# A change to a kernel

A Trainium2 kernel in raw Bass. Each change is traced through the code before it is run; then its result is given, and at the end why.

## The inputs

From the reference program:

~~~python
kernel_name = 'mk_sandwich_d2_jaxref_r8_c45b1c'
~~~

The reference program's inputs, by name, type and shape:

~~~text
L0_attn_X: float32 [2, 1024, 256]
L0_attn_Wq: float32 [256, 256]
L0_attn_bq: float32 [256]
L0_attn_Wk: float32 [256, 256]
L0_attn_bk: float32 [256]
L0_attn_Wv: float32 [256, 256]
L0_attn_bv: float32 [256]
L0_attn_Wo: float32 [256, 256]
L0_attn_bo: float32 [256]
L0_ffn_w_gate: int8 [256, 1024]
L0_ffn_w_up: int8 [256, 1024]
L0_ffn_w_down: int8 [1024, 256]
L0_ffn_s_gate: float32 [1024]
L0_ffn_s_up: float32 [1024]
L0_ffn_s_down: float32 [256]
L1_attn_W: float32 [256, 768]
L1_attn_b: float32 [768]
L1_ffn_w1: float32 [1024, 256]
L1_ffn_b1: float32 [1024]
L1_ffn_w2: float32 [256, 1024]
L1_ffn_b2: float32 [256]
~~~

## The kernel

This version passes the check below. Parts that the changes do not touch are left out, as marked.

~~~python
from contextlib import ExitStack
import numpy as np
from concourse import mybir
F32 = mybir.dt.float32
F16 = mybir.dt.float16
BF16 = mybir.dt.bfloat16
I8 = mybir.dt.int8
ALU = mybir.AluOpType
ACT = mybir.ActivationFunctionType
AX_X = mybir.AxisListType.X
P = 128
HEADS = 16
QUAD = 4
BANK = 512
# ... lines 15 to 18 left out
QS = 16.0
FS = 1.0 / 16.0
BIG = 3.0e38
TWICE_QQ = float(np.array([QS * QS] * 2, np.float16).view(np.float32)[0])
class Tally:
    def __init__(self, sem, step=1):
        self.sem, self.step, self.count, self.value = sem, step, 0, {}
    def mark(self, *key):
        self.count += self.step
        self.value[key] = self.count
def sandwich(nc, x_in, wq, wk, wv, wo, bqk, bv, bo, wg, wu, wd, sg, su, sd, w2, b2qkv, w1t, b1, w2t, b2, out):
    B, S, D = x_in.shape
    TOK = B * S
    NT = TOK // P
    CH = BANK
    TC = CH // P
    NC = TOK // CH
    CB = S // CH
    KC = D // P
    DH = D // HEADS
    INTER = 4 * wg.shape[1]
    FB = INTER // P
    NQ = HEADS // QUAD
    NQUADS = B * NQ
    KT = S // P
    NST = 3
    assert D == KC * P and DH * 8 == P and QUAD * 32 == P and CB == 2 and NC == 4
    whole = ExitStack()
    with whole:
        def sem(name):
            return whole.enter_context(nc.semaphore(name))
        def sb(stack, name, shape, dt):
            return stack.enter_context(nc.sbuf_tensor(name, shape, dt))
# ... lines 52 to 86 left out
        den_scr = nc.dram_tensor("den_scratch", [NQUADS, QUAD, S], F32, kind="Internal")
        rec_scr = nc.dram_tensor("rec_scratch", [NQUADS, QUAD, S], F32, kind="Internal")
# ... lines 89 to 113 left out
        def ln_rows(dve, mv, stats, tiles):
            for i, t in enumerate(tiles):
# ... lines 116 to 121 left out
        VW = DH + 1
        assert (NQUADS - 1) % NST == 1
        LOADS = (((0, slice(0, 2 * DH)), (2 * DH, slice(0, DH))),
                 ((0, slice(2 * DH, 3 * DH)), (DH, slice(2 * DH, 4 * DH))))
        QK_ROWS, ROWS = 3 * DH, 3 * DH + 2
        HALF = P // 2
        stacks_of = {i: (sb(life, f"q_st{i}", [P, 2, S], F16), sb(life, f"k_st{i}", [P, 2, S], F16)) for i in (0, 2, 1)}
        q_st, k_st = ([stacks_of[i][n] for i in range(NST)] for n in range(2))
        v_aug = sb(life, "v_aug", [P, NT, HEADS * VW + 32 - VW], F32)
        behind = sb(life, "behind", [P, 4, P + HALF], BF16)
        pick = sb(life, "pick", [P, P + HALF], BF16)
        parts = sb(life, "parts", [P, 2, QUAD, KT, 4], F32)
        rowmax = sb(life, "rowmax", [P, 2, QUAD, KT], F32)
        max_scaled = sb(life, "max_scaled", [QUAD * KT, P], F32)
        max_hl = sb(life, "max_hl", [QUAD * KT, 2, 2, P], F16)
# ... lines 137 to 141 left out
        ps = pb(whole, "ps", [P, 8, BANK], F32)
        ph = ExitStack()
        w0_hi = sb(ph, "w0_hi", [P, KC, 3 * D], F16)
        w0_lo = sb(ph, "w0_lo", [P, KC, 3 * D], F16)
# ... lines 146 to 148 left out
        assert TOK == KC * INTER
        bqk_sb = sb(ph, "bqk_sb", [P, 4], F32)
        bqk16 = sb(ph, "bqk16", [P, 4], F32)
        bv_b = sb(ph, "bv_b", [P, D], F32)
        ones = sb(ph, "ones", [P, P], F32)
        wsum = sb(ph, "wsum", [P, 2], F32)
        stats0 = sb(ph, "stats0", [P, TC, 6], F32)
        mv0 = sb(ph, "mv0", [P, 2, TC, 2], F32)
        rstd0 = sb(ph, "rstd0", [P, 2, TC], F32)
        xt_hi0 = sb(ph, "xt_hi0", [P, 2, KC, CH], F16)
        xt_lo0 = sb(ph, "xt_lo0", [P, 2, KC, CH], F16)
        qk16 = sb(ph, "qk16", [P, 2, 4, KC, CH], F16)
# ... lines 161 to 174 left out
        qk_hi = sem("qk_hi")
        qk_lo = sem("qk_lo")
        v_made = sem("v_made")
        v_done = sem("v_done")
        wsum_done = sem("wsum_done")
        scales_made = sem("scales_made")
        thr_made = sem("thr_made")
        wl_lo_done = sem("wl_lo_done")
        wsum_all = sem("wsum_all")
        wl_hi_done = sem("wl_hi_done")
        i8_cast = sem("i8_cast")
# ... lines 186 to 192 stand in the diff
        ps_s = ps[:, 0:4, :].rearrange("p (a b) n -> p a b n", a=2)
        ps_m = ps[:, 4:7, :]
        ps_o = ps[:, 7, :]
        KINDS = [([(t, 0, 4)], (slice(t, t + 1), 0)) for t in range(TC, KT)]
        KINDS += [([(t, 0, 2), (t + TC, TC, 2)], (slice(t, KT, TC), 1)) for t in (3, 2)]
        KINDS += [([(t, t // 2 * 2 if t < TC else TC + (t - TC) // 2 * 2, 1) for t in (1, 3, 5, 7)], (slice(1, KT, 2), 2))]
        KINDS += [([(t, t, 1) for t in range(TC * d, TC * (d + 1))], (slice(TC * d, TC * (d + 1)), 3)) for d in range(2)]
        DIAGONAL = len(KINDS) - 2
# ... lines 201 to 216 stand in the diff
        max_full = sem("max_full")
        max_turned = sem("max_turned")
        max_split = sem("max_split")
        max_out = sem("max_out")
        max_rows_in = [sem(f"max_rows_in{i}") for i in range(2)]
        scores_made = sem("scores_made")
        exp_done = sem("exp_done")
        masked = sem("masked")
        pv_done = sem("pv_done")
        o_copied = sem("o_copied")
        den_out = sem("den_out")
        den_in = sem("den_in")
        rec_done = sem("rec_done")
        rec_out = sem("rec_out")
        rec_in = [sem(f"rec_in{i}") for i in range(2)]
        attn_done = sem("attn_done")
# ... lines 233 to 240 stand in the diff
        life.close()
        ph = whole
        NH, NA = 6, 4
        xt_hi = sb(ph, "xt_hi2", [P, 2, KC, CH], F16)
        xt_lo = sb(ph, "xt_lo2", [P, 2, KC, CH], F16)
        h_lo = sb(ph, "h_lo", [P, 2, FB, CH], F16)
        h_hi = sb(ph, "h_hi", [P, 2, FB, CH], F16)
        act_out = sb(ph, "act_out", [P, NA, CH], F32)
        h32 = sb(ph, "h32", [P, NH, CH], F32)
        qt = sb(ph, "qt", [P, KC, TOK], F32)
        kt32 = sb(ph, "kt32", [P, 2, CH], F32)
        sums = sb(ph, "sums", [P, 4, KC, NC], F32)
        tot = sb(ph, "tot", [P, B, 4, KC], F32)
        y_l = sb(ph, "y_l", [P, TC, D], F32)
        stats_l = sb(ph, "stats_l", [P, TC, 6], F32)
        mv_l = sb(ph, "mv_l", [P, TC, 2], F32)
        rstd_l = sb(ph, "rstd_l", [P, TC], F32)
        sq_junk = sb(ph, "sq_junk", [P, CH], BF16)
        kv_junk = sb(ph, "kv_junk", [P, CH], BF16)
# ... lines 260 to 262 left out
        for word in (
# ... lines 264 to 269 left out
                "GU:3.1 GU:3.2 TURN2:0 ADD1:1 GU:3.3 GU:3.4 GU:3.5 DOWN1:2.0 GU:3.6 LNS2:1 DOWN1:2.1 GU:3.7 DOWN1:2.2 "
                "DOWN1:2.3 LOW2:0 DOWN1:3.0 DOWN1:3.1 SCALE1:2 STAT1:2 ADD1:2 LNN2:1 LNS2:2 SCALE1:3 DOWN1:3.2 STAT1:3 "
                "QKV:0.0 LOW2:1 DOWN1:3.3 TURN2:1 KV:0 QKV:0.1 QKV:0.2 QKV:1.0 LNN2:2 ADD1:3 QKV:1.1 QKV:1.2 TURN2:2 "
                "LNS2:3 QKV:2.0 BACK:0 TURN2:3 KV:1 QKV:2.1 LOW2:2 LNN2:3 FACTOR:0 QKV:2.2 STAT2:0 LOW2:3 QKV:3.0 ADD2:0 "
                "KV:2 LNS3:0 STAT2:1 BACK:1 LNN3:0 ADD2:1 QKV:3.1 QKV:3.2 KV:3 LOW3:0 FACTOR:1 TURN3:0 LNS3:1 UP:0.0 "
                "STAT2:2 BACK:2 UP:0.1 UP:0.2 LNN3:1 ADD2:2 LNS3:2 LOW3:1 TURN3:1 UP:0.3 BACK:3 STAT2:3 UP:1.0 LNN3:2 "
                "UP:1.1 ADD2:3 UP:1.2 LNS3:3 TURN3:2 UP:1.3 DOWN3:0.0 DOWN3:0.1 DOWN3:0.2 LOW3:2 LNN3:3 STAT3:0 UP:2.0 "
                "DOWN3:0.3 UP:2.1 TURN3:3 ADD3:0 UP:2.2 UP:2.3 DOWN3:1.0 DOWN3:1.1 DOWN3:1.2 UP:3.0 DOWN3:1.3 UP:3.1 "
                "LOW3:3 DOWN3:2.0 STAT3:1 UP:3.2 UP:3.3 DOWN3:2.1 ADD3:1 DOWN3:2.2 DOWN3:2.3 DOWN3:3.0 STAT3:2 DOWN3:3.1 "
                "DOWN3:3.2 STAT3:3.0 DOWN3:3.3 ADD3:2 STAT3:3.1 STAT3:3.2 ADD3:3.0 ADD3:3.1 ADD3:3.2 ").split():
            kind, at = word.split(":")
# ... lines 281 to 287 stand in the diff
        TILED = ("WO", "DOWN1", "DOWN3")
        slot_use = {s[0:2]: n for n, s in enumerate(s for s in ORDER if s[0] in SLOTTED and s[2:] in ((), (0,)))}
        filled = {s[0:2]: n + 1 for n, s in enumerate(
            s for s in ORDER if s[0] in SLOTTED and s[2:] == ((TC - 1,) if s[0] in TILED else ()))}
        NPAIR = {"GU": FB, "QKV": 3, "UP": FB // 2}
        BLOCKED = [s for s in ORDER if s[0] in NPAIR]
        pair_use = {s: n for n, s in enumerate(BLOCKED)}
        def numbered(*kinds):
            return {s: n for n, s in enumerate(s for s in ORDER if s[0].rstrip("0123") in kinds)}
        PARTS = (slice(0, 2), slice(2, 3), slice(3, 4))
        outs, lns, turns = numbered("STAT"), numbered("LNN"), numbered("TURN")
        adds = {("STAT" + s[0][-1], *s[1:]): n + 1 for s, n in numbered("ADD").items()}
        def part_of(s):
            return slice(0, TC) if len(s) == 2 else PARTS[s[2]]
        LATE_ADDS = [s for s in ORDER if s[0] == "ADD3" and s[1] >= NC // 2]
        scaled = {("STAT3", *s[1:]): n + 1 for n, s in enumerate(LATE_ADDS)}
# ... lines 304 to 309 left out
        hidden = {key: m for m, key in enumerate(HIDDEN)}
        hiddens = {s: n for n, s in enumerate(dict.fromkeys(key[0:2] for key in HIDDEN))}
# ... lines 312 to 325 left out
        def with_lag(kind, lag):
            mine = [m for m, key in enumerate(HIDDEN) if key[0] == kind]
# ... lines 328 to 342 left out
        def high_half(engine, m):
# ... lines 344 to 347 left out
            nc.scalar.activation(h_hi[:, n % 2, HIDDEN[m][2], :], h32[:, m % NH, :], ACT.Copy).then_inc(hi_done, 1)
# ... lines 349 to 386 left out
            return slot_of(source)[:, i * D:(i + 1) * D]
        def pair_of(key):
            return ps_blk[pair_use[key] % 2]
        with nc.Block() as block:
            @block.sync
            def _(sp):
                def stacks(i, *which):
                    b, g = i // NQ, i % NQ
                    m = g * QUAD * DH // P
                    if i % NQ == m * P // (QUAD * DH):
# ... lines 397 to 403 stand in the diff
                    for w in which:
                        for r, part in LOADS[w]:
                            for f in range(2):
                                at, n = f * HALF + r, part.stop - part.start
                                sp.dma_start((q_st, k_st)[w][i % NST][at:at + n], rows[f, part])\
                                    .then_inc(stacks_in[i % NST], 16)
                def max_rows(i):
                    sp.wait_ge(max_split, i + 1)
                    for r in range(2):
                        sp.dma_start(q_st[i % NST][QK_ROWS + r:P:HALF].rearrange("f p (t n) -> f (p t) n", n=P),
                                     max_hl[:, i % 2, r, :]).then_inc(max_rows_in[i % 2], 16)
                def store_den(i):
                    sp.wait_ge(o_copied, CB * (i + 1))
                    sp.dma_start(den_scr[i], o_sb[DH:P:32, i % 2, :]).then_inc(den_out, 16)
                def load_den(i):
                    sp.wait_ge(den_out, 16 * (i + 1))
                    sp.dma_start(den[:, i % 2, :], den_scr[i].rearrange("h (a b) -> (h a) b", b=32)).then_inc(den_in, 16)
                def spread_den(i):
                    sp.wait_ge(rec_done, i + 1)
                    sp.dma_start(rec_scr[i].rearrange("h (a b) -> (h a) b", b=32), den[:, i % 2, :]).then_inc(rec_out, 16)
                    sp.wait_ge(rec_out, 16 * (i + 1))
                    if i >= 2:
                        sp.wait_ge(attn_done, i - 1)
                    for h in range(QUAD):
                        sp.dma_start(rec_b[32 * h:32 * h + 32, i % 2, :],
                                     rec_scr[i, h, :].partition_broadcast(32)).then_inc(rec_in[i % 2], 16)
                def gather(i):
                    sp.wait_ge(attn_done, i + 1)
                    b, g = divmod(i, NQ)
                    for h in range(QUAD):
                        k, row = divmod((QUAD * g + h) * DH, P)
                        sp.dma_start(attn[row:row + DH, k, b * S:(b + 1) * S], o_sb[32 * h:32 * h + DH, i % 2, :])\
                            .then_inc(attn_in[i % 2], 16)
                def load_x(c):
                    src = x_in.rearrange("b (n p) d -> p (b n) d", p=P)[:, TC * c:TC * (c + 1), :]
                    sp.dma_start(x[:, TC * c:TC * (c + 1), :], src).then_inc(x_loaded[c], 16)
                def store_qk(c, blocks):
                    for u in blocks:
                        m = u // 2
                        heads = scratch[m * P // DH:(m + 1) * P // DH, :, c * CH:(c + 1) * CH]
                        for a, made in ((2 * (u % 2), qk_hi), (2 * (u % 2) + 1, qk_lo)):
                            sp.wait_ge(made, 4 * c + u + 1)
                            sp.dma_start(heads[:, a * DH:(a + 1) * DH, :], qk16[:, c % 2, a, m, :]).then_inc(qk_stored[c][m], 16)
                for c in range(NC):
                    load_x(c)
                for n, (w, blocks) in enumerate(((w1t, KC), (w2t, FB))):
                    sp.dma_start(w12f[:, n, :].rearrange("p (k n) -> p k n", k=blocks),
                                 w.rearrange("(k p) n -> p k n", p=P)).then_inc(tern_loaded, 16)
                sp.dma_start(wlf[:], w2.rearrange("(k p) n -> p k n", p=P)).then_inc(wl_loaded, 16)
                for dst, src in ((sg_sb, sg), (su_sb, su), (b1_sb, b1), (bl_sb, b2qkv)):
                    sp.dma_start(dst[:], src).then_inc(small_loaded, 16)
                for dst, src in ((sd_b, sd), (b2_b, b2)):
                    sp.dma_start(dst[:], src.partition_broadcast(P)).then_inc(small_loaded, 16)
                sp.dma_start(wo_sb[:], wo.rearrange("(k p) n -> p k n", p=P)).then_inc(wo_loaded, 16)
                sp.dma_start(bo_b[:], bo.partition_broadcast(P)).then_inc(small_loaded, 16)
                sp.wait_ge(w0_done, 1)
                for n, w in enumerate((wg, wu, wd)):
                    sp.dma_start(i8_words[:, n, :].rearrange("p (k n) -> p k n", n=w.shape[1]),
# ... lines 462 to 471 left out
                for i in range(NQUADS):
                    if i >= 2:
                        gather(i - 2)
                    if i >= 1:
                        more = i + NST - 1 < NQUADS
                        store_den(i - 1)
                        if more:
                            stacks(i + NST - 1, 0)
                        load_den(i - 1)
                        if more:
                            stacks(i + NST - 1, 1)
                        spread_den(i - 1)
                    if i + 1 < NQUADS:
                        max_rows(i + 1)
                store_den(NQUADS - 1)
                gather(NQUADS - 2)
                load_den(NQUADS - 1)
                spread_den(NQUADS - 1)
                gather(NQUADS - 1)
                n = 0
                for s in ORDER:
                    if s[0] == "ADD3":
                        n += 1
                        sp.wait_ge(x_final, adds[("STAT3", *s[1:])])
                        tiles = slice(TC * s[1] + part_of(s).start, TC * s[1] + part_of(s).stop)
                        dst = out.rearrange("b (n p) d -> p (b n) d", p=P)[:, tiles, :]
                        sp.dma_start(dst, x[:, tiles, :]).then_inc(stored, 16)
                sp.wait_ge(stored, 16 * n)
            @block.tensor
            def _(pe):
                def take_slot(s):
                    n = slot_use[s[0:2]]
                    if n == 0:
                        pe.wait_ge(max_out, NQUADS)
                        pe.wait_ge(max_read, NQUADS * MAXES)
                    elif n == 3:
                        pe.wait_ge(o_copied, CB * NQUADS)
                    else:
                        pe.wait_ge(*freed[used[n - 1 if n <= 2 else n - 2]])
                    return slot_of(s)
                def take_pair(key):
# ... lines 513 to 519 stand in the diff
                    ps = take_pair(s)
                    for i, (terms, col) in enumerate(halves):
                        cols = slice(col * P, (col + 1) * P)
                        jobs = [(w, r, k) for k in range(KC) for w, r in terms]
                        for j, (w, r, k) in enumerate(jobs):
                            last = nc.tensor.matmul(ps[:, i, :], w[:, k, cols], r[:, par, k, :],
                                                    start=j == 0, stop=j == len(jobs) - 1)
                    last.then_inc(pair_made, 1)
                def project(s):
                    c, i = s[1:3]
                    if i == 0:
# ... lines 531 to 533 left out
                        for arrived in attn_in:
                            pe.wait_ge(arrived, 16 * QUAD * (NQ // 2) * (c // CB + 1))
                        take_slot(s)
                    rows = slice((TC * c + i) * P, (TC * c + i + 1) * P)
                    to = slot_of(s)[:, i * D:(i + 1) * D]
                    nc.tensor.matmul(to, add3[:], bias3[:, 0, :], start=True, stop=False)
                    for k in range(KC):
                        last = nc.tensor.matmul(to, attn[:, k, rows], wo_sb[:, k, :], start=False, stop=k == KC - 1)
                    if i == TC - 1:
                        last.then_inc(slot_made, 1)
                def stage(s):
# ... lines 545 to 547 left out
                    elif kind.startswith("TURN"):
                        ps = take_slot(s)
                        pe.wait_ge(xn_ready, turns[s] + 1)
                        for i in range(TC):
                            for k in range(KC):
                                last = nc.tensor.transpose(ps[:, k * CH + i * P:k * CH + (i + 1) * P],
# ... lines 554 to 565 left out
                    elif kind in ("DOWN1", "DOWN3"):
# ... lines 567 to 572 left out
                        to = tile_of((kind, c), i)
                        if kind == "DOWN3":
                            nc.tensor.matmul(to, add3[:], bias3[:, 1, :], start=True, stop=False)
                        for f in range(FB):
                            for h in (h_hi, h_lo):
                                last = nc.tensor.matmul(to, h[:, n % 2, f, i * P:(i + 1) * P], w[:, f, :],
# ... lines 579 to 592 left out
                def masks(out, half):
                    rows = slice(half * HALF, (half + 1) * HALF)
                    at = half * HALF
                    lower, upper = out[:], out.rearrange("p (b n) -> p b n", n=P)[:, :, HALF:]
                    return ((lower, pick[rows, HALF:HALF + P], behind[rows, :, at:at + P]),
                            (upper, pick[rows, 0:P], behind[rows, :, at:at + HALF]))
                def piece_pair(i, n):
                    pair, kind = PAIRS[n // 2]
                    if n == 0:
                        pe.wait_ge(stacks_in[i % NST], 16 * 8 * (i // NST + 1))
# ... lines 603 to 613 left out
                    jobs, at = [[], []], 0
# ... lines 615 to 617 left out
                    for t, first, count in blocks:
                        for half in range(2):
                            rows = slice(half * HALF, half * HALF + QK_ROWS)
                            jobs[half].append((outs[half][:, at:at + count * P], q_st[i % NST][rows, pair, t * P:(t + 1) * P],
                                               k_st[i % NST][rows, pair, first * P:(first + count) * P]))
                        at += count * P
                    apart = kind < DIAGONAL
                    for j in range(len(jobs[0])):
                        end = j == len(jobs[0]) - 1
                        for half in range(2):
                            if half and j == 0 and i * MAXES + n:
                                pe.wait_ge(max_read, i * MAXES + max(n - 1, 0))
                            last = nc.tensor.matmul(*jobs[half][j], start=apart or j == 0, stop=apart or end)
                            if end:
                                last.then_inc(max_made, 1)
                def turn_max(i):
# ... lines 634 to 675 stand in the diff
                    start, stop = issued[0], min(stop, NQUADS * MAXES)
                    issued[0] = max(start, stop)
                    for m in range(start, stop, 2):
                        i, k = divmod(m, MAXES)
                        piece_pair(i, k)
                        if k == 0 and i:
                            turn_max(i - 1)
                    if start < NQUADS * MAXES <= stop:
                        turn_max(NQUADS - 1)
                def turn(c):
                    pe.wait_ge(xn_done, c + 1)
# ... lines 687 to 694 left out
                def make_qk(c, u, between=0):
# ... lines 696 to 702 left out
                    cols = slice(D * (u % 2) + (u // 2) * P, D * (u % 2) + (u // 2 + 1) * P)
                    terms = [(w, r, k) for k in range(KC) for w, r in ((w0_hi, hi), (w0_hi, lo), (w0_lo, hi))]
                    for j, (w, r, k) in enumerate(terms):
# ... lines 706 to 709 left out
                def make_v(c, half, between=0):
# ... lines 711 to 713 left out
                    for i in range(2):
                        if i:
                            pieces(between)
                        rows = slice((2 * half + i) * P, (2 * half + i + 1) * P)
                        terms = [(r, w, k) for k in range(KC) for r, w in ((hi, w0_hi), (hi, w0_lo), (lo, w0_hi))]
                        for j, (r, w, k) in enumerate(terms):
                            last = nc.tensor.matmul(ps_v[:, i, :], r[:, k, rows], w[:, k, 2 * D:3 * D],
# ... lines 721 to 723 left out
                for c in range(CB + 1):
                    for u in range(4 if c < CB else 3):
# ... lines 726 to 739 left out
                pe.wait_ge(act_step, 2)
                pe.wait_ge(qk_t32, 4 * NC)
                nc.tensor.matmul(ps_w, ones[:], wsum[:], start=True, stop=True).then_inc(wsum_all, 1)
                pieces(MAXES + LEAD)
                def multiply(n):
                    product(*divmod(n, NU))
                    if n in EARLY_TILE:
                        stage(FIRST[EARLY_TILE[n]])
                    elif n == EARLY_TURN - LAG:
                        stage(FIRST[-2])
                for i in range(NQUADS):
# ... lines 751 to 757 stand in the diff
                            multiply(i * NU + at[step])
                        at[step] += 1
                for n in range(NQUADS * NU - LAG, NQUADS * NU):
                    multiply(n)
                for s in LATE:
                    stage(s)
            @block.scalar
            def _(act):
                sc = 1.0 / (XS * WS)
                def stage(s):
                    kind, c = s[0:2]
                    if kind.startswith("TURN"):
# ... lines 770 to 773 left out
                        nc.scalar.activation(xt_hi[:, turns[s] % 2].rearrange("p k n -> p (k n)"), slot_of(s),
                                             ACT.Copy).then_inc(turn_hi, 1)
                    elif kind == "GU":
                        f, m = s[2], hidden[s]
                        if m == 0:
                            act.wait_ge(pv_done, NU * NQUADS)
# ... lines 780 to 783 left out
                        nc.scalar.activation(act_out[:, m % NA, :], pair_of(s)[:, 0, :], ACT.Silu,
                                             scale=sg_sb[:, f:f + 1]).then_inc(silu_done, 1)
                    elif kind == "UP":
                        act.wait_ge(pair_made, pair_use[s] + 1)
                        for f in (2 * s[2], 2 * s[2] + 1):
# ... lines 789 to 791 left out
                            nc.scalar.activation(h32[:, m % NH, :], src, ACT.Gelu,
                                                 bias=b1_sb[:, f:f + 1], scale=1.0 / XS).then_inc(h32_done, 1)
                            if f == 0:
                                act.wait_ge(slot_made, down_made[n - 2])
                            nc.scalar.activation(h_hi[:, n % 2, f, :], src, ACT.Gelu,
                                                 bias=b1_sb[:, f:f + 1], scale=1.0 / XS).then_inc(hi_done, 1)
                    elif kind == "QKV" and s[2] < 2:
                        f = s[2]
                        act.wait_ge(pair_made, pair_use[s] + 1)
                        for i in range(2):
                            bias = bl_sb[:, 2 * f + i:2 * f + i + 1]
                            src = pair_of(s)[:, i, :]
                            if f == 0:
                                nc.scalar.activation(qt[:, i, c * CH:(c + 1) * CH], src, ACT.Identity, bias=bias, scale=sc)
                            else:
                                if c >= 1:
                                    act.wait_ge(kv_done, 2 * (c - 1) + i + 1)
                                nc.scalar.activation(kt32[:, i, :], src, ACT.Identity, bias=bias, scale=sc,
# ... lines 810 to 812 left out
                            nc.scalar.activation(sq_junk[:], src, ACT.Square, bias=bias, scale=sc,
                                                 accum_out=sums[:, f, i, c:c + 1]).then_inc(q_done, 1)
                    elif s in LATE_ADDS:
# ... lines 816 to 820 left out
                        for i in range(part_of(s).start, part_of(s).stop):
                            last = nc.scalar.activation(scaled_in(s)[:, i, :], tile_of(("DOWN3", c), i), ACT.Copy,
                                                        scale=rstd[:, i:i + 1])
                        last.then_inc(y_made, 1)
                    if kind in ("GU", "DOWN1"):
                        for m in HIGH.get(s, ()):
                            high_half(act, m)
                def scale_max(i):
                    act.wait_ge(max_turned, i + 1)
                    if i:
                        act.wait_ge(max_split, i)
                    nc.scalar.activation(max_scaled[:], ps_m[0:QUAD * KT, max_slot(i, MAXES), 0:P], ACT.Copy,
# ... lines 833 to 839 stand in the diff
                for n, w in enumerate((wq, wk, wv)):
                    act.dma_start(w0f[:, :, n * D:(n + 1) * D], w.rearrange("(k p) n -> p k n", p=P)).then_inc(qkv_w_loaded, 16)
                act.dma_start(bqk_sb[:], bqk).then_inc(bqk_loaded, 16)
                act.dma_start(bv_b[:], bv.partition_broadcast(P)).then_inc(bqk_loaded, 16)
                act.wait_ge(qkv_w_loaded, 48)
                nc.scalar.activation(w0_hi[:], w0f, ACT.Copy, scale=WS).then_inc(w0_hi_done, 1)
                def high(c):
                    act.wait_ge(turned, c + 1)
                    if c >= 2:
                        act.wait_ge(v_made, 2 * (c - 1))
                        act.wait_ge(qk_made, 4 * (c - 1))
                    nc.scalar.activation(xt_hi0[:, c % 2], ps_t, ACT.Copy).then_inc(xt_hi_done, 1)
                def weight_sum(i):
                    act.wait_ge(tern_loaded, 32)
                    then(act, "act", nc.scalar.activation(below[:], w12f[:, i, :], ACT.Abs, accum_out=wsum[:, i:i + 1]))
                def widen(n, dst):
                    act.wait_ge(i8_loaded, 48)
                    nc.scalar.activation(dst[:].rearrange("p a b -> p (a b)"), i8[:, n, :], ACT.Copy).then_inc(i8_cast, 1)
                high(0)
                act.wait_ge(bq_done, 1)
                for c in range(NC):
                    for u in range(4):
# ... lines 862 to 865 left out
                        nc.scalar.activation(t32[:, n % 2, :], ps_q[u % 2], ACT.Identity,
                                             bias=bqk16[:, 2 * a + m:2 * a + m + 1], scale=QS / (XS * WS)).then_inc(qk_t32, 1)
# ... lines 868 to 870 left out
                        nc.scalar.activation(qk16[:, c % 2, 2 * a, m, :], t32[:, n % 2, :], ACT.Copy).then_inc(qk_hi, 1)
# ... lines 872 to 877 left out
                        elif (c, u) == (3, 0):
                            act.wait_ge(wl_loaded, 16)
                            nc.scalar.activation(wl_hi[:], wlf[:], ACT.Copy, scale=WS).then_inc(wl_hi_done, 1)
# ... lines 881 to 884 left out
                widen(2, wd16)
                act.wait_ge(wsum_all, 1)
                nc.scalar.activation(thr[:, 0, :], ps_w, ACT.Copy, scale=1.0 / (D * INTER)).then_inc(wsum_done, 1)
                for c in range(2, NC):
                    for m in range(KC):
                        act.wait_ge(qk_stored[c][m], 16 * 4)
                copied = 0
                scale_max(0)
                for i in range(NQUADS):
                    for u in range(NU):
                        n = i * NU + u
# ... lines 896 to 910 stand in the diff
                act.wait_ge(scales_made, 3)
                nc.scalar.activation(table[:], sg_sb[:, 0:1], ACT.Silu)
                for s in LATE:
                    stage(s)
            @block.gpsimd
            def _(pool):
                def rstd(var, dst, scale, done):
                    then(pool, "pool", nc.gpsimd.tensor_scalar(dst, var, EPS, None, ALU.add))
                    last = nc.gpsimd.tensor_tensor(dst, dst, minus_half[:, 0:dst.shape[1]], ALU.pow)
                    if scale != 1.0:
                        then(pool, "pool", last)
                        last = nc.gpsimd.tensor_scalar(dst, dst, scale, None, ALU.mult)
                    last.then_inc(done, 1)
                def stage(s):
                    kind, c = s[0:2]
                    if kind == "NORM":
                        normalise(NQUADS - 1)
                    elif kind.startswith("STAT"):
# ... lines 929 to 932 left out
                        if kind != "STAT3" or s in scaled:
                            pool.wait_ge(out_rstd, outs[s] + 1)
                            tiles = slice(TC * c + part.start, TC * c + part.stop)
# ... lines 936 to 941 left out
                    elif kind == "FACTOR":
                        b = c
                        pool.wait_ge(q_done, 4 * CB * (b + 1))
                        pool.wait_ge(k_done, 2 * CB * (b + 1))
                        t = tot[:, b]
                        then(pool, "pool", nc.gpsimd.tensor_tensor(t[:, 0:3], sums[:, 0:3, :, CB * b], sums[:, 0:3, :, CB * b + 1],
# ... lines 948 to 952 left out
                        pool.wait_ge(kv_done, 2 * CB * (b + 1))
                        then(pool, "pool", nc.gpsimd.tensor_tensor(t[:, 3], sums[:, 3, :, CB * b], sums[:, 3, :, CB * b + 1], ALU.add))
                        then(pool, "pool", nc.gpsimd.tensor_tensor(t[:, 3], t[:, 3], t[:, 2], ALU.add))
                        nc.gpsimd.tensor_tensor(t[:, 3], t[:, 3], t[:, 1], ALU.mult).then_inc(factor_done, 1)
                    for m in LOW.get(s, ()):
                        n, f = hiddens[HIDDEN[m][0:2]], HIDDEN[m][2]
                        pool.wait_ge(hi_done, m + 1)
                        if n >= 2 and f == 0:
                            pool.wait_ge(slot_made, down_made[n - 2])
                        nc.gpsimd.tensor_tensor(h_lo[:, n % 2, f, :], h32[:, m % NH, :], h_hi[:, n % 2, f, :],
                                                ALU.subtract).then_inc(lo_done, 1)
                def normalise(i):
                    pool.wait_ge(rec_in[i % 2], 16 * QUAD * (i // 2 + 1))
                    pool.wait_ge(o_copied, CB * (i + 1))
                    nc.gpsimd.tensor_tensor(o_sb[:, i % 2, :], o_sb[:, i % 2, :], rec_b[:, i % 2, :], ALU.mult).then_inc(attn_done, 1)
                then(pool, "pool", nc.gpsimd.memset(ident[:], 0.0))
                nc.gpsimd.affine_select(out=ident[:], in_=ident[:], compare_op=ALU.not_equal, fill=1.0,
                                        base=0, pattern=[[-1, P]], channel_multiplier=1).then_inc(consts, 1)
                nc.gpsimd.memset(minus_half[:], -0.5).then_inc(consts, 1)
                nc.gpsimd.memset(ones[:], 1.0).then_inc(consts, 1)
                pool.wait_ge(consts, 3)
                nc.gpsimd.memset(owed[:], 0.0)
                then(pool, "pool", nc.gpsimd.memset(add3[:], 0.0))
                for n in range(3):
                    nc.gpsimd.memset(add3[32 * n:32 * n + 1, :], 1.0).then_inc(add3_made, 1)
                    pool.wait_ge(add3_made, n + 1)
                for st in k_st:
# ... lines 980 to 993 left out
                nc.gpsimd.affine_select(out=behind[:], in_=behind[:], compare_op=ALU.is_ge, fill=-BIG, base=0,
                                        pattern=[[0, 4], [-1, P + HALF]], channel_multiplier=1).then_inc(masks_made, 1)
                then(pool, "pool", nc.gpsimd.memset(pick[:], 0.0))
                for half in range(2):
                    rows = slice(half * HALF, (half + 1) * HALF)
                    nc.gpsimd.tensor_copy(pick[rows, HALF:P], ident[rows, rows]).then_inc(masks_made, 1)
                    pool.wait_ge(masks_made, 3 + half)
                nc.gpsimd.memset(v_aug[:, :, 0:HEADS * VW].rearrange("p n (h e) -> p n h e", e=VW)[:, :, :, DH], 1.0).then_inc(v_ones, 1)
                nc.gpsimd.memset(v_aug[:, :, HEADS * VW:], 1.0).then_inc(v_ones, 1)
# ... lines 1003 to 1038 left out
                    if i >= 2:
                        pool.wait_ge(max_rows_in[i % 2], 32 * (i // 2))
                    hi, lo = max_hl[:, i % 2, 0, :], max_hl[:, i % 2, 1, :]
                    then(pool, "pool", nc.gpsimd.tensor_copy(hi, max_scaled[:]))
                    nc.gpsimd.tensor_tensor(lo, max_scaled[:], hi, ALU.subtract).then_inc(max_split, 1)
                    pool.wait_ge(max_split, i + 1)
                split_max(0)
                for i in range(NQUADS):
                    for k, u in enumerate(DIAGS):
                        n = i * NU + u
                        if i == 0 and k == TC:
# ... lines 1050 to 1062 stand in the diff
                            normalise(i - 1)
                for s in LATE:
                    stage(s)
            @block.vector
            def _(dve):
                def stage(s):
                    kind, c = s[0:2]
                    tiles = range(TC * c, TC * (c + 1))
                    if kind == "RECIP":
                        reciprocals(NQUADS - 1)
                    elif kind == "SCALE1":
# ... lines 1074 to 1128 left out
                    elif kind.startswith("LNN"):
# ... lines 1130 to 1133 left out
                        for i, t in enumerate(tiles):
# ... lines 1135 to 1152 left out
                    elif kind == "FACTOR":
                        dve.wait_ge(factor_done, c + 1)
                        for chunk in range(CB * c, CB * (c + 1)):
                            for k in range(KC):
                                q = qt[:, k, chunk * CH:(chunk + 1) * CH]
                                last = nc.vector.tensor_scalar(q, q, tot[:, c, 3, k:k + 1], None, ALU.mult)
                            last.then_inc(q_scaled, 1)
                    for m in GATED.get(s, ()):
                        f = HIDDEN[m][2]
                        if m == 0:
                            dve.wait_ge(pv_done, NU * NQUADS)
# ... lines 1164 to 1168 left out
                def maxima(i, n):
                    pair, kind = PAIRS[n // 2]
                    h, (blocks, (tiles, slot)) = 2 * (n % 2) + pair, KINDS[kind]
# ... lines 1172 to 1174 left out
                    dst = parts[:, i % 2, h, tiles, slot]
# ... lines 1176 to 1216 left out
                def copy_v(c, half):
# ... lines 1218 to 1220 left out
                    for i in range(2):
                        last = nc.vector.scalar_tensor_tensor(
                            v_aug[:, TC * c + 2 * half + i, 0:HEADS * VW].rearrange("p (h e) -> p h e", e=VW)[:, :, 0:DH],
# ... lines 1224 to 1235 left out
                nc.vector.tensor_scalar(bqk16[:], bqk_sb[:], QS, None, ALU.mult).then_inc(bq_done, 1)
# ... lines 1237 to 1252 left out
                for i in range(NQUADS):
# ... lines 1254 to 1260 left out
                for s in FIRST:
                    if s[0] == "LNN1":
                        reciprocals(NQUADS - 2)
# ... lines 1264 to 1296 left out
~~~

## The check

Each version is built for the chip and then run in the instruction-level simulator with its race detector on. The run must end, and the outputs must be finite and agree with the reference within bounds. A version can fail by a data race, a semaphore race, a deadlock, NaN or inf, wrong values, a read of memory that it has not written, or a refusal by the build. The simulator fills memory that was never written with NaN and refuses most reads of bytes that still belong to an earlier tile.

## Change 1, to the kernel above

~~~diff
--- before.py
+++ after.py
@@ -186,7 +186,9 @@
         bq_done = sem("bq_done")
         ph.close()
         ph = ExitStack()
-        probs = sb(ph, "probs", [P, 3, QUAD, CH], F32)
+        QC, NPROBS = CH // 2, 6
+        CQ = S // QC
+        probs = sb(ph, "probs", [P, NPROBS, QUAD, QC], F32)
         o_sb = sb(ph, "o_sb", [P, 2, S], F32)
         den = sb(ph, "den", [P, 2, 32], F32)
         rec_b = sb(ph, "rec_b", [P, 2, S], F32)
@@ -201,16 +203,18 @@
         PAIRS = [(pair, kind) for pair in range(2) for kind in range(len(KINDS))]
         MAXES = 2 * len(PAIRS)
         assert sum(n for k in KINDS for _, _, n in k[0]) == KT * (KT + 1) // 2
-        UNITS = [(c, j) for c in range(CB) for j in range(TC * (c + 1))]
+        UNITS = [(c, j) for c in range(CQ) for j in range(QC // P * (c + 1))]
         NU = len(UNITS)
-        DIAGS = [u for u, (c, j) in enumerate(UNITS) if j >= TC * c]
+        DIAGS = [u for u, (c, j) in enumerate(UNITS) if j >= QC // P * c]
+        ENDS = [u for u, (c, j) in enumerate(UNITS) if c % 2 and j == QC // P * (c + 1) - 1]
         JOBS = [("q", 2, 3), ("v", 2, 1), ("q", 3, 0), ("q", 3, 1), ("v", 3, 0), ("q", 3, 2), ("q", 3, 3), ("v", 3, 1)]
         PIECES_AT = {job: (4 * n + 4, 4 * n + 6) for n, job in enumerate(JOBS)}
-        ROUND = "SSPVSPVSPSSPVSPSVPSSPVSPSVPSSPVPSSPVPSSPVSPSPVSPSVPSSV"
-        assert [ROUND.count(kind) for kind in "SPV"] == [2 * NU, len(PAIRS), NU]
+        ROUND = "SPVSPVSPVSPVSPVSPVSPVSPVSPVSPVSPVSPVSPVSPVSPVSPVSPVSPVSVSV"
+        assert [ROUND.count(kind) for kind in "SPV"] == [NU, len(PAIRS), NU]
         LEAD = 8
-        LAG = 2
-        MAX_AT = 9
+        LAG = 3
+        MAX_AT = 16
+        SPLIT_AT = min(u for u in DIAGS if u >= MAX_AT)
         stacks_in = [sem(f"stacks_in{i}") for i in range(NST)]
         max_made = sem("max_made")
         max_read = sem("max_read")
@@ -233,8 +237,11 @@
         attn_in = [sem(f"attn_in{i}") for i in range(2)]
         def width(u):
             c, j = UNITS[u]
-            first = max(CH * c, P * j)
-            return first, CH * (c + 1) - first
+            first = max(QC * c, P * j)
+            return first, QC * (c + 1) - first
+        def scores_at(u, slot):
+            w = width(u)[1]
+            return ps_s[:, slot, :, 0:2 * w].rearrange("p h (a n) -> p a h n", a=2)
         def max_slot(i, n):
             return (i * (MAXES + 1) + n) % 3
         ph.close()
@@ -281,7 +288,7 @@
             ORDER.append((kind, *(int(n) for n in at.split("."))))
         LAST = NU * (NQUADS - 1)
         EARLY_TILE = {LAST - LAG + i: i for i in range(TC)}
-        EARLY_TURN = LAST + 10
+        EARLY_TURN = LAST + 13
         FIRST, LATE = ORDER[:TC + 6], ORDER[TC + 6:]
         assert FIRST[0][0] == "WO" and FIRST[-2][0] == "TURN1"
         SLOTTED = ("WO", "TURN1", "DOWN1", "TURN2", "BACK", "TURN3", "DOWN3")
@@ -397,7 +404,7 @@
                         for c in range(CB * b, CB * (b + 1)):
                             sp.wait_ge(qk_stored[c][m], 16 * 4)
                     if i >= NST:
-                        sp.wait_ge(scores_made, 2 * NU * (i - NST + 1))
+                        sp.wait_ge(scores_made, NU * (i - NST + 1))
                     if i < NST:
                         sp.wait_ge(stack_rows, i + 1)
                     rows = scratch[g * QUAD:(g + 1) * QUAD, :, b * S:(b + 1) * S].rearrange("(p f) r t -> f r p t", f=2)
@@ -513,7 +520,7 @@
                     if pair_use[key] >= 2:
                         pe.wait_ge(*pair_freed[pair_use[key] - 2])
                     elif pair_use[key] == 0:
-                        pe.wait_ge(exp_done, 2 * NU * NQUADS)
+                        pe.wait_ge(exp_done, NU * NQUADS)
                     return pair_of(key)
                 def blocks(s, halves):
                     par = turns[(BEFORE[s[0]], s[1])] % 2
@@ -634,42 +641,44 @@
                     pe.wait_ge(max_full, i + 1)
                     nc.tensor.transpose(ps_m[0:QUAD * KT, max_slot(i, MAXES), 0:P],
                                         rowmax[:, i % 2].rearrange("p h t -> p (h t)"), ident[:]).then_inc(max_turned, 1)
-                def scores(i, u, pair):
+                def scores(i, u):
                     c, j = UNITS[u]
                     first, w = width(u)
-                    if u == 0 and pair == 0:
+                    if u == 0:
                         pe.wait_ge(max_rows_in[i % 2], 32 * (i // 2 + 1))
                         if i == 0:
                             pe.wait_ge(xt_lo_done, NC)
                             pe.wait_ge(qk_t32, 4 * NC)
                             pe.wait_ge(v_done, 2 * NC)
-                    n = 2 * (i * NU + u) + pair
+                    n = i * NU + u
                     if n >= 2:
                         pe.wait_ge(exp_done, n - 1)
-                    for h in range(2):
-                        rows = slice(h * HALF, h * HALF + ROWS)
-                        last = nc.tensor.matmul(ps_s[:, pair, h, 0:w], k_st[i % NST][rows, pair, j * P:(j + 1) * P],
-                                                q_st[i % NST][rows, pair, first:first + w], start=True, stop=True)
+                    to = scores_at(u, n % 2)
+                    for pair in range(2):
+                        for h in range(2):
+                            rows = slice(h * HALF, h * HALF + ROWS)
+                            last = nc.tensor.matmul(to[:, pair, h, :], k_st[i % NST][rows, pair, j * P:(j + 1) * P],
+                                                    q_st[i % NST][rows, pair, first:first + w], start=True, stop=True)
                     last.then_inc(scores_made, 1)
                 def product(i, u):
                     c, j = UNITS[u]
                     first, w = width(u)
                     n = i * NU + u
-                    pe.wait_ge(exp_done, 2 * n + 2)
+                    pe.wait_ge(exp_done, n + 1)
                     if n == 0:
                         pe.wait_ge(v_ones, 2)
                         pe.wait_ge(wsum_done, 1)
                     if u in DIAGS:
                         pe.wait_ge(masked, i * len(DIAGS) + DIAGS.index(u) + 1)
-                    if j == 0 and i * CB + c >= 1:
-                        pe.wait_ge(o_copied, i * CB + c)
-                    at = first - CH * c
+                    if j == 0 and c % 2 == 0 and n:
+                        pe.wait_ge(o_copied, i * CB + c // 2)
+                    at = first - CH * (c // 2)
                     tile = (i // NQ) * KT + j
                     for h in range(QUAD):
                         head = QUAD * (i % NQ) + h
                         last = nc.tensor.matmul(ps_o[32 * h:32 * h + 32, at:at + w],
-                                                v_aug[:, tile, VW * head:VW * head + 32], probs[:, n % 3, h, 0:w],
-                                                start=j == 0, stop=j == TC * (c + 1) - 1)
+                                                v_aug[:, tile, VW * head:VW * head + 32], probs[:, n % NPROBS, h, 0:w],
+                                                start=j == 0, stop=j == QC // P * (c + 1) - 1)
                     last.then_inc(pv_done, 1)
                 issued = [0]
                 def pieces(stop):
@@ -751,7 +760,7 @@
                     at = {"S": 0, "P": 0, "V": -LAG}
                     for step in ROUND:
                         if step == "S":
-                            scores(i, *divmod(at[step], 2))
+                            scores(i, at[step])
                         elif step == "P":
                             pieces(issued[0] + 2)
                         elif i or at[step] >= 0:
@@ -833,7 +842,7 @@
                                          scale=-1.0 / (QS * QS)).then_inc(max_out, 1)
                 def copy_out(n):
                     i, c = divmod(n, CB)
-                    act.wait_ge(pv_done, i * NU + (TC if c == 0 else NU))
+                    act.wait_ge(pv_done, i * NU + ENDS[c] + 1)
                     if i >= 2 and c == 0:
                         act.wait_ge(attn_in[i % 2], 16 * QUAD * (i // 2))
                     nc.scalar.activation(o_sb[:, i % 2, c * CH:(c + 1) * CH], ps_o, ACT.Copy).then_inc(o_copied, 1)
@@ -896,15 +905,14 @@
                         first, w = width(u)
                         if u == MAX_AT and i + 1 < NQUADS:
                             scale_max(i + 1)
-                        if n >= 3:
-                            act.wait_ge(pv_done, n - 2)
-                        for pair in range(2):
-                            act.wait_ge(scores_made, 2 * n + pair + 1)
-                            nc.scalar.activation(probs[:, n % 3, 2 * pair:2 * pair + 2, 0:w], ps_s[:, pair, :, 0:w],
-                                                 ACT.Exp, scale=0.25 / (QS * QS)).then_inc(exp_done, 1)
+                        if n >= NPROBS:
+                            act.wait_ge(pv_done, n - NPROBS + 1)
+                        act.wait_ge(scores_made, n + 1)
+                        nc.scalar.activation(probs[:, n % NPROBS].rearrange("p (a h) n -> p a h n", a=2)[:, :, :, 0:w],
+                                             scores_at(u, n % 2), ACT.Exp, scale=0.25 / (QS * QS)).then_inc(exp_done, 1)
                         if n == EARLY_TURN:
                             stage(FIRST[-2])
-                        if (u == TC - 1 + LAG) or (u == LAG - 1 and i):
+                        if u - LAG in ENDS or (u == LAG - 1 and i):
                             copy_out(copied)
                             copied += 1
                 copy_out(copied)
@@ -1050,13 +1058,13 @@
                             pool.wait_ge(wl_hi_done, 1)
                             then(pool, "pool", nc.gpsimd.tensor_scalar(wlf[:], wlf[:], WS, None, ALU.mult))
                             nc.gpsimd.tensor_tensor(wl_lo[:], wlf[:], wl_hi[:], ALU.subtract).then_inc(wl_lo_done, 1)
-                        if u == MAX_AT and i + 1 < NQUADS:
+                        if u == SPLIT_AT and i + 1 < NQUADS:
                             split_max(i + 1)
                         if i == NQUADS - 1 and k == TC:
                             for s in FIRST:
                                 stage(s)
-                        pool.wait_ge(exp_done, 2 * n + 2)
-                        tri = probs[:, n % 3, :, 0:P]
+                        pool.wait_ge(exp_done, n + 1)
+                        tri = probs[:, n % NPROBS, :, 0:P]
                         nc.gpsimd.affine_select(out=tri, in_=tri, compare_op=ALU.is_ge, fill=0.0, base=0,
                                                 pattern=[[0, QUAD], [1, P]], channel_multiplier=-1).then_inc(masked, 1)
                         if k == len(DIAGS) - 1 and i >= 1:
~~~

### Trace

1. The diff, in order.
- `probs` changes from 3×4×512 to 6×4×256 F32; `QC`, `NPROBS` and `CQ` are new.
- `UNITS`, `DIAGS`, `ENDS`, `ROUND`, `LAG`=3, `MAX_AT`=16 and `SPLIT_AT` are set.
- `width` is redone, and `scores_at` is a new view of PSUM banks 0 to 3.
- `EARLY_TURN` becomes `LAST + 13`.
- SP's `stacks` wait on `scores_made` loses the factor 2, as does `take_pair`'s wait on `exp_done`.
- `scores` writes both pairs and increments once; `product` has new waits, columns and `probs` slots.
- The PE loop calls `scores(i, at[step])`.
- ACT: the `copy_out` wait, one Exp per unit, and the copy points.
- Pool: the split point, the mask's wait and its slot.

2. Sizes. `CB == 2`, `NC == 4` and `CH` = 512 give S=1024, TOK=2048, B=2 and KT=8. `DH * 8 == P` gives DH=16, D=256, KC=2 and NQUADS=8. Units number 2+4+6+8 = 20. DIAGS = 0,1,4,5,10,11,18,19, still 8. ENDS = 5,19. SPLIT_AT = 18. `KINDS` has 4+2+1+2 = 9 entries, so `PAIRS` is 18 and MAXES is 36. `ROUND` is eighteen `SPV` and then `SVSV`: 20 S, 18 P, 20 V, which meets the assert. `probs` is 3·4·512·4 = 24576 bytes before and 6·4·256·4 = 24576 after, so every later address stays.

3. Does `scores_at` put two row tiles in one bank? `ps_s[:, slot, :, 0:2 * w]` has h as the bank: h=0 goes to bank 2·slot, h=1 to 2·slot+1. The pair only moves columns, at pair·w. For w=256 the two pairs fill 512 columns exactly; for w=128, 256. Rows start at 0 and 64, so different row tiles stay in different banks. The second pair's `start=True` clears written-bits over the bank, not data, as the Trainium skill's PSUM page states; pair 0 was a complete single matmul, so its values remain.

4. Is a scores slot rewritten before it is read? Unit n uses slot n%2 and waits `exp_done, n - 1`. Exp of unit n-2 raises the count to n-1. At n=2 that is 1, at n=159 it is 158. The first two units sit behind the u==0 waits on `xt_lo_done`, `qk_t32` and `v_done`. Exp waits `scores_made, n + 1`, raised by the last of four matmuls, and PE matmuls complete in order.

5. Exp operands: the output is `(a h)` split as [2,2,w], the input a,h,n with the same shape; head 2·pair+h as before. ACT may read PSUM across two banks. Can Exp overwrite live `probs`? Slot n%6 waits `pv_done, n - 5`, that is product n-6. At n=6, product 0 is done. PE issues V(n-6) three triples before S(n), so no cycle.

6. Masks. For j=2c, first = 256c = 128j; for j=2c+1, first = 128j. The triangle is therefore columns 0:128 of the slot in both cases. Pool waits `exp_done, n + 1`, and product waits `masked` by DIAGS index. Units off the diagonal begin at 256c with j<2c and need no mask.

7. Accumulation in `ps_o`. For c=0 the groups write columns 0..255 and 128..255. For c=1, j=0 has at=256 and w=256 with `start=True`, which clears bits for the whole bank in that quadrant. Is c=0's sum open then? Units 0 and 1 precede unit 2, so it is finished and its data stays. Units 3 and 4 have at=256, unit 5 at=384. The first write covers all 256 columns. For c=2 the same happens after the copy.

8. Copies. ACT copies at u=8 (c=0, needs `pv_done` 20i+6) and at u=2 of the next quad (c=1, needs 20(i+1)). V5 is issued in triple 8 after S8; V(i-1,19) in triple 2 after S2. Product u=6 waits `o_copied` 2i+1 and u=0 waits 2i; V6 is issued after S9, which needs only exp 7, and V0 after S3, which needs exp 1. No ring. Fifteen copies occur in the loop and the final `copy_out(copied)` is number 15, the sixteenth.

9. The riskiest order is max handling. Before round 0, `pieces(MAXES + LEAD)` gives issued=44. P index k starts at 44+2k, so m=72 falls at k=14: `piece_pair(2, 0)` and `turn_max(1)` after S14. The transposed tile's slot is reached again by piece 2 of that quad: (37·2+2)%3 = 1 and (37+36)%3 = 1. That is P15, after S15. Its guard is in left-out lines; if it waits for `max_out`, ACT supplies it at u=16 before Exp 16, needing Exp 15 and S15, both available. Exp 15 needs V9, issued in triple 12. No cycle, exactly by placement at 16. For i=6 the last piece is k=13, with `turn_max(7)` there.

10. `split_max(i+1)` runs on Pool at u=18, after `scale_max` at u=16. Every mask before it is issued already, and V18 follows in the next round's triple 1. But S(i+1,0) waits `max_rows_in`: SP's `max_rows` needs only split and its own earlier den work for quad i-1. That chain was released by the copy at u=2. Closed.

11. DVE's reciprocals sit partly in left-out lines 1254 to 1260. Before V(i-1,19) PE now issues three piece pairs instead of two, so DVE must have read about eleven maxima of the next quad before blocking on that quad's denominators. The printed lines do not place that call; nothing printed shows a cycle.

12. Early tail. WO stages follow V(LAST-3..LAST), in triples 0 to 3 of the last round; slot 0 waits `max_out` 8 and `max_read` 288, both supplied by round 6. TURN1 follows V(LAST+10), u=10, k=4 in DIAGS; before, V(LAST+8) was u=8, also k=4. Pool's FIRST stages precede that mask in both. ACT waits for it after Exp 13, and S13 is issued ahead of V10, so no ring. `take_pair` waits `exp_done` 160, the true total; `stacks` waits 20 per quad, also right.

13. Forecast. No count, column or slot is found wrong. The riskiest new access is the two-pair write into one scores bank, closed by `exp_done, n - 1`; the remaining doubt is the unseen DVE placement. A pass is expected.

Verdict before the run: it passes the check (chance of passing: 83 in 100).

### Result

The version passed the check.

## Why change 1 passed

A near version failed with a data race:

~~~text
PsumBankConflict: PSUM bank conflict (core 0): PE WRITE(ps) and the earlier Activation READ(ps) both use PSUM bank 7, partitions 0-31, and nothing orders them: the earlier instruction is Activation instruction #56 and engine PE is only synchronized with Activation instructions through #54.
Prior Instruction I-4972 : ACT Activation wait:S[pv_done]>=2 out=[dt.float32@o_sb_set:[[2048, 128], [1, 256]]] in=[dt.float32@ps_set+3584:[[4096, 128], [1, 256]], 0, 1, 0] func=ActivationFunctionType.Copy  update:S[o_copied]++1
[cut]
~~~

From that version to this one (the hunks that bear on the fault; 4 others are left out):

~~~diff
--- before.py
+++ after.py
@@ -207,5 +207,5 @@
         NU = len(UNITS)
         DIAGS = [u for u, (c, j) in enumerate(UNITS) if j >= QC // P * c]
-        ENDS = [u for u, (c, j) in enumerate(UNITS) if j == QC // P * (c + 1) - 1]
+        ENDS = [u for u, (c, j) in enumerate(UNITS) if c % 2 and j == QC // P * (c + 1) - 1]
         JOBS = [("q", 2, 3), ("v", 2, 1), ("q", 3, 0), ("q", 3, 1), ("v", 3, 0), ("q", 3, 2), ("q", 3, 3), ("v", 3, 1)]
         PIECES_AT = {job: (4 * n + 4, 4 * n + 6) for n, job in enumerate(JOBS)}
@@ -671,7 +671,7 @@
                     if u in DIAGS:
                         pe.wait_ge(masked, i * len(DIAGS) + DIAGS.index(u) + 1)
-                    if j == 0 and i * CQ + c >= 2:
-                        pe.wait_ge(o_copied, i * CQ + c - 1)
-                    at = first - QC * c + c % 2 * QC
+                    if j == 0 and c % 2 == 0 and n:
+                        pe.wait_ge(o_copied, i * CB + c // 2)
+                    at = first - CH * (c // 2)
                     tile = (i // NQ) * KT + j
                     for h in range(QUAD):
@@ -842,10 +842,9 @@
                                          scale=-1.0 / (QS * QS)).then_inc(max_out, 1)
                 def copy_out(n):
-                    i, c = divmod(n, CQ)
+                    i, c = divmod(n, CB)
                     act.wait_ge(pv_done, i * NU + ENDS[c] + 1)
                     if i >= 2 and c == 0:
                         act.wait_ge(attn_in[i % 2], 16 * QUAD * (i // 2))
-                    nc.scalar.activation(o_sb[:, i % 2, c * QC:(c + 1) * QC], ps_o[:, c % 2 * QC:(c % 2 + 1) * QC],
-                                         ACT.Copy).then_inc(o_copied, 1)
+                    nc.scalar.activation(o_sb[:, i % 2, c * CH:(c + 1) * CH], ps_o, ACT.Copy).then_inc(o_copied, 1)
                 for n, w in enumerate((wq, wk, wv)):
                     act.dma_start(w0f[:, :, n * D:(n + 1) * D], w.rearrange("(k p) n -> p k n", p=P)).then_inc(qkv_w_loaded, 16)
~~~

Bank 7 (`ps_o`, 512 columns) is where the near version failed. `QC` splits each copied chunk into two 256-column groups in that one bank, so a copy of only one half can read while PE writes the other.

The passing code copies only after odd `c`. `ENDS` is 5 and 19, so `copy_out` waits for `pv_done` of `i * NU` + 6 or + 20 and reads all of `ps_o`. The next group starts at `j == 0 and c % 2 == 0`, and waits on `pe.wait_ge(o_copied, i * CB + c // 2)`: unit 6 waits 2i+1, unit 0 of a later quad waits 2i. Units 2 to 5 need no wait, because no copy runs between units 0 and 5.

The near version had an end for every `c`, so the copy with `wait:S[pv_done]>=2` reads 256 columns at 3584, which is 7·512. Its product waited only if `i * CQ + c >= 2`. That is false for c=1 of quad 0, so that group waits for no copy. Where the product does wait, it asks for `i * CQ + c - 1` copies, one fewer than the groups before it, so at that point the copy of the group just before it, in the other half, is not awaited. The message says PE is synchronized only through Activation #54, while the copy is #56. The PE write is not named; unit 2's product is likely.

The rule is the Trainium skill's PSUM page and the message: engines collide per bank and quadrant, even on disjoint columns.

On a chip. No chip run of this version is shown, and a pass in the simulator leaves that open.

The trace in hindsight. The forecast was right. No step's conclusion is proved false. The "only" in step 10 is too narrow: before `max_rows(i + 1)` SP's own order also passes `gather(i - 2)`, which waits on `attn_done`, and the `stacks` loads, which wait on `scores_made`. Both of those waits ask for earlier quads, so the step's conclusion stands.

Steps 2 and 8 hold the deciding numbers: `ENDS` 5 and 19, unit 6 waiting 2i+1, unit 0 waiting 2i. Step 8 uses them only to exclude a ring and does not ask whether a copy and a product can meet in bank 7. Step 13 then ranks the scores banks as riskiest, whereas the near run failed in `ps_o`.

Step 9 leaves the piece's guard open and step 11 the placement of DVE's reciprocals; both rest on left-out lines. The pass settles that neither blocks the simulated run.

To carry over. When a change splits one PSUM bank's accumulation into column groups, check that a copy of one group is ordered against matmuls into the other group, since bank and quadrant decide the conflict and not the columns.
